# A change to a kernel

A Trainium2 kernel in Tile. Each change is traced through the code before it is run; then its result is given, and at the end why.

## The inputs

From the reference program:

~~~python
kernel_name = 'mk_seq_postln_d1_jaxref_r8_15ba76'
_drawn_inputs = setup_inputs
def setup_inputs(seed: int=0):
    np.random.seed(seed)
    _w = jnp.asarray
    def _L0_attn_setup():
        import jax, jax.numpy as jnp
        import numpy as np
        D_MODEL = 256
        N_HEADS = 16
        SEQ_LEN = 256
        BATCH = 2
        BIAS_MAX = 8.0
        def alibi_bias(n_heads, seq_len, dtype):
            pos = jnp.arange(1 - seq_len, 1, dtype=dtype)
            m = jnp.arange(1, n_heads + 1, dtype=dtype) * (BIAS_MAX / n_heads)
            slopes = 1.0 / 2.0 ** m
            return pos[None, :] * slopes[:, None]
        key = jax.random.key(seed)
        k1, k2, k3 = jax.random.split(key, 3)
        s = 1.0 / np.sqrt(D_MODEL)
        x = jax.random.normal(k1, (BATCH, SEQ_LEN, D_MODEL), dtype=jnp.float32)
        Wqkv = jax.random.normal(k2, (3 * D_MODEL, D_MODEL), dtype=jnp.float32) * s
        b_qkv = jnp.zeros((3 * D_MODEL,), dtype=jnp.float32)
        Wout = jax.random.normal(k3, (D_MODEL, D_MODEL), dtype=jnp.float32) * s
        b_out = jnp.zeros((D_MODEL,), dtype=jnp.float32)
        return {'x': x, 'Wqkv': Wqkv, 'b_qkv': b_qkv, 'Wout': Wout, 'b_out': b_out}
    _L0_attn_in = _L0_attn_setup()
    def _L0_ffn_setup():
        import jax, jax.numpy as jnp
        import numpy as np
        TOP_K = 8
        key = jax.random.key(seed)
        k0, k1, k2, k3, k4 = jax.random.split(key, 5)
        B, S, H = (1, 128, 256)
        E, I = (64, 96)
        return {'hidden_states': jax.random.normal(k0, (B, S, H), dtype=jnp.float32), 'gate_w': jax.random.normal(k1, (E, H), dtype=jnp.float32) * 0.02, 'w1': jax.random.normal(k2, (E, H, I), dtype=jnp.float32) * 0.02, 'w3': jax.random.normal(k3, (E, H, I), dtype=jnp.float32) * 0.02, 'w2': jax.random.normal(k4, (E, I, H), dtype=jnp.float32) * 0.02}
    _L0_ffn_in = _L0_ffn_setup()
    _d = {'L0_attn_x': _L0_attn_in['x'], 'L0_attn_Wqkv': _L0_attn_in['Wqkv'], 'L0_attn_b_qkv': _L0_attn_in['b_qkv'], 'L0_attn_Wout': _L0_attn_in['Wout'], 'L0_attn_b_out': _L0_attn_in['b_out'], 'L0_ffn_gate_w': _L0_ffn_in['gate_w'], 'L0_ffn_w1': _L0_ffn_in['w1'], 'L0_ffn_w3': _L0_ffn_in['w3'], 'L0_ffn_w2': _L0_ffn_in['w2']}
    _x0 = _d['L0_attn_x']
    _d['L0_attn_x'] = jax.random.normal(jax.random.fold_in(jax.random.key(seed), 1), (2, 512, 256), dtype=_x0.dtype)
    del _x0
    return _d
def setup_inputs(seed=0):
    import zlib
    import numpy as np
    out = dict(_drawn_inputs(seed))
    spreads = {'L0_attn_b_qkv': (0.0, 0.1), 'L0_attn_b_out': (0.0, 0.1)}
    factors = {'L0_ffn_gate_w': 8.0, 'L0_ffn_w1': 8.0, 'L0_ffn_w3': 8.0, 'L0_ffn_w2': 8.0}
    for name, (base, spread) in spreads.items():
        noise = np.random.default_rng([zlib.crc32(name.encode()), seed]).standard_normal(out[name].shape)
        drawn = base * np.exp(spread * noise) if base else spread * noise
        out[name] = jnp.asarray(drawn.astype(out[name].dtype))
    for name, factor in factors.items():
        out[name] = (out[name] * factor).astype(out[name].dtype)
    return out
~~~

## The kernel

This version passes the check below. Parts that the changes do not touch are left out, as marked.

~~~python
from contextlib import ExitStack
import numpy as np
import concourse.bacc as bacc
import concourse.bass as bass
import concourse.tile as tile
from concourse import mybir
from concourse._compat import with_exitstack
from concourse.bass_utils import run_bass_kernel_spmd
from concourse.masks import make_identity
F32 = mybir.dt.float32
I32 = mybir.dt.int32
AF = mybir.ActivationFunctionType
ALU = mybir.AluOpType
AX = mybir.AxisListType
PSUM = bass.MemoryType.PSUM
P = 128
B, S, D = 2, 512, 256
T = B * S
H, HD = 16, 16
HP = 32
NG = H * HP // P
NQ = S // P
W2 = 2 * P
NT = T // P
# ... lines 25 to 54 stand in the diff
    const = ctx.enter_context(tc.tile_pool(name="const", bufs=1))
    wpool = ctx.enter_context(tc.tile_pool(name="wpool", bufs=1))
    dram = ctx.enter_context(tc.tile_pool(name="dram", bufs=1, space=bass.MemoryType.DRAM))
    att = ExitStack()
    attc = att.enter_context(tc.tile_pool(name="attc", bufs=1))
    x1 = const.tile([P, NT, XW], F32, name="x1")
    tid = x1.bitcast(I32)
    xv = x.rearrange("(n p) d -> p n d", p=P)
    nc.sync.dma_start(x1[:, :NQ, :D], xv[:, :NQ, :])
    wqk_s = attc.tile([P, 2, DC, H * HP], F32, name="wqk_s")
# ... lines 65 to 82 left out
    weights = {}
    def load_weights(pool, e, **kw):
        w = pool.tile([P, 2, WW], F32, tag=kw.pop("tag", f"w{e}"), name=f"w{e}", **kw)
        nc.sync.dma_start(w, wall[e : e + 2].rearrange("e p f -> p e f"))
        weights[e], weights[e + 1] = w[:, 0, :], w[:, 1, :]
# ... lines 88 to 97 left out
    nc.gpsimd.iota(pos, pattern=[[1, S]], base=1 - S, channel_multiplier=0, allow_small_or_imprecise_dtypes=True)
    kadd = attc.tile([P, NG, S], F32, name="kadd")
    steps = attc.tile([P, S], F32, name="steps")
    nc.gpsimd.memset(steps, 1.0)
    for r in range(0, P, HP):
        part = steps[r : r + HP, :]
        nc.gpsimd.affine_select(
            out=part, in_=part, compare_op=ALU.is_ge, fill=0.0, base=-HD - 2, pattern=[[0, S]], channel_multiplier=1
        )
        nc.gpsimd.affine_select(
            out=part, in_=part, compare_op=ALU.is_ge, fill=0.0, base=CH * (HD + 1), pattern=[[1, S]], channel_multiplier=-CH
        )
# ... lines 110 to 115 stand in the diff
    nc.gpsimd.affine_select(
        out=before, in_=ones, compare_op=ALU.is_gt, fill=0.0, base=0, pattern=[[1, P]], channel_multiplier=-1
    )
    pid = const.tile([P, 1], F32, name="pid")
    nc.gpsimd.iota(pid, pattern=[[0, 1]], base=0, channel_multiplier=1, allow_small_or_imprecise_dtypes=True)
    eid = const.tile([P, E], F32, name="eid")
    nc.gpsimd.iota(eid, pattern=[[1, E]], base=0, channel_multiplier=0, allow_small_or_imprecise_dtypes=True)
    begin = const.tile([P, E], F32, name="begin")
    nc.vector.tensor_scalar(begin, eid, float(CAP), 1.0, ALU.mult, ALU.add)
# ... lines 125 to 148 stand in the diff
    qT, kT, vs, xTs_ = [], [], [], []
    for b in range(B):
        qT.append(qkv.tile([P, NG, S], F32, name=f"qT{b}"))
        kT.append(qkv.tile([P, NG, S], F32, name=f"kT{b}"))
        vs.append(qkv.tile([P, NQ, H, HP], F32, name=f"v{b}"))
        xTs_.append(qkv.tile([P, DC, S], F32, name=f"xT{b}"))
        nc.gpsimd.memset(vs[b], 0.0)
        nc.gpsimd.memset(vs[b][:, :, :, 0:1], 1.0)
    maxima = [[qkv.tile([P, 2, P], F32, name=f"maxima{h}_{n}") for n in range(3)] for h in range(2)]
    for h in range(2):
        for m in maxima[h]:
            nc.gpsimd.memset(m, 0.0)
            for a in range(2):
                late_ = m[:, a, :].rearrange("p (j r) -> p j r", r=HP)[:, :, HD + 2 : HD + 1 + NC]
                nc.gpsimd.affine_select(
                    out=late_,
                    in_=late_,
                    compare_op=ALU.is_ge,
                    fill=-1.0e9 / SCALE,
                    base=(2 * h + a) * P - CH,
# ... lines 169 to 177 stand in the diff
        stats = {}
        def turn_x(b, c):
            pt = ps_s.tile([P, S], F32, tag="ps", name=f"pxT{b}_{c}")
            for n in range(NQ):
                nc.tensor.transpose(pt[:, n * P : (n + 1) * P], x1[:, b * NQ + n, c * P : (c + 1) * P], ident)
            nc.scalar.copy(xTs_[b][:, c, :], pt)
        def residual(b):
            nc.gpsimd.tensor_tensor(
                x1[:, b * NQ : (b + 1) * NQ, :D],
                x1[:, b * NQ : (b + 1) * NQ, :D],
                bo_s.unsqueeze(1).to_broadcast([P, NQ, D]),
                ALU.add,
            )
        def query_key(b, g, t):
            pq = ps_s.tile([P, S], F32, tag="ps", name=f"pq{b}_{g}_{t}")
            for c in range(DC):
                nc.tensor.matmul(
                    pq, lhsT=wqk_s[:, t, c, g * P : (g + 1) * P], rhs=xTs_[b][:, c, :], start=(c == 0), stop=(c == DC - 1)
                )
            if t == 0:
                nc.scalar.activation(qT[b][:, g, :], pq, AF.Identity, bias=bqk_s[:, 0, g : g + 1])
            else:
                nc.vector.tensor_tensor(kT[b][:, g, :], pq, kadd[:, g, :], ALU.add)
        def value(b, n):
            pv = ps_s.tile([P, S], F32, tag="ps", name=f"pv{b}_{n}")
# ... lines 203 to 222 left out
        def scores(u, a):
            s, g, js = heads_of(u)
            b, h = blocks_[s]
            q = 2 * h + a
            n = (q + 1) * P
            m = maxima_of(s, g)
            pss = []
            for j in js:
                ps = ps_s.tile([P, S], F32, tag="ps", name=f"ps{u}_{a}_{j}")
                r = slice(j * HP, (j + 1) * HP)
                nc.tensor.matmul(
                    ps[:, :n], lhsT=qT[b][r, g, q * P : (q + 1) * P], rhs=kT[b][r, g, :n], start=True, stop=True
                )
                pss.append(ps)
            for j, ps in zip(js, pss):
                junk = sm.tile([P, S], F32, tag="neg", name=f"neg{u}_{a}_{j}", bufs=2)
                nc.vector.tensor_tensor_reduce(
                    out=junk[:, :n],
                    in0=ps[:, :n],
                    in1=mask[:, S - n :],
                    scale=-1.0,
                    scalar=BIG,
                    op0=ALU.add,
                    op1=ALU.min,
                    accum_out=m[:, a, j * HP + HD + 1 : j * HP + HD + 2],
                )
        lowered = {}
# ... lines 250 to 256 stand in the diff
            nc.vector.tensor_tensor(ql, pm[:, :W2], qT[b][:, g, h * W2 : (h + 1) * W2], ALU.add)
            lowered[s, g] = ql
        probs = {}
        def parts_of(h):
            parts = []
            for k in range(0, 2 * h, 2):
                parts.append([(k, 0, 0), (k + 1, 0, W2)])
            parts.append([(2 * h, 0, 0), (2 * h + 1, P, W2)])
            return parts
        def exponentials(u, part):
# ... lines 267 to 269 left out
            todo = parts_of(h)[part]
# ... lines 271 to 293 left out
        def values(s, g):
            b, h = blocks_[s]
            if g % 2 == 0:
                ctxs[s, g // 2] = ps_c.tile([P, 2, W2], F32, tag="pc", name=f"pc{s}_{g}")
            pc = ctxs[s, g // 2][:, g % 2, :]
            u = s * NPAIR + 2 * g
            prs = [[probs.pop((u + v, part)) for part in range(h + 1)] for v in range(2)]
            for part, todo in enumerate(parts_of(h)):
                for k, first, col in todo:
                    for j in range(4):
                        nc.tensor.matmul(
                            pc[j * HP : (j + 1) * HP, first:],
                            lhsT=vs[b][:, k, 4 * g + j, :],
                            rhs=prs[j // 2][part][:, j % 2, col : col + W2 - first],
                            start=(k == 0),
                            stop=(k == 2 * h + 1),
                        )
            if g == 0:
                raw[s] = st.tile([P, NG, W2], F32, tag="raw", name=f"raw{s}")
            nc.scalar.copy(raw[s][:, g, :], pc)
        ctxn, ctxT = {}, {}
# ... lines 315 to 321 stand in the diff
            rs = st.tile([P, H, 1], F32, tag="rs", name=f"rs{i}")
            nc.vector.reciprocal(rs, heads[:, :, 0:1])
            c_s = st.tile([P, D], F32, tag="ctx", name=f"ctx{i}")
            nc.vector.tensor_tensor(
                c_s.rearrange("p (h d) -> p h d", d=HD), heads[:, :, 1 : 1 + HD], rs.to_broadcast([P, H, HD]), ALU.mult
            )
# ... lines 328 to 334 stand in the diff
            nc.scalar.copy(cT, pm[:, :D])
            ctxT[i] = cT
# ... lines 337 to 343 stand in the diff
                )
            nc.vector.tensor_tensor(x1[:, i, :D], pm[:, :D], x1[:, i, :D], ALU.add)
            mv = st.tile([P, 2], F32, tag="mv", name=f"mv{i}")
# ... lines 347 to 365 stand in the diff
                        pm[:, c * W2 + a * P : c * W2 + (a + 1) * P], x1[:, i + a, c * P : (c + 1) * P], ident
                    )
            x1Ts[s] = st.tile([P, DC, W2], F32, tag="x1T", name=f"x1T{s}", bufs=1)
            nc.scalar.copy(x1Ts[s].rearrange("p c q -> p (c q)"), pm)
        scatters = []
# ... lines 371 to 377 stand in the diff
                        pm[:, a * E : (a + 1) * E],
                        lhsT=x1Ts[s][:, c, a * P : (a + 1) * P],
                        rhs=gate_s[:, c, :],
                        start=(c == 0),
                        stop=(c == DC - 1),
                    )
            lg = st.tile([P, 2, E], F32, tag="lg", name=f"lg{s}")
            nc.vector.tensor_copy(lg.rearrange("p q e -> p (q e)"), pm[:, : 2 * E])
            top = st.tile([P, 2, 8], F32, tag="top", name=f"top{s}")
            rest = st.tile([P, 2, E], F32, tag="rest", name=f"rest{s}")
# ... lines 388 to 402 left out
            den2 = st.tile([P, 2], F32, tag="den2", name=f"den2{s}")
            nc.vector.tensor_reduce(den2, rest, AX.X, ALU.add)
            nc.vector.tensor_scalar(den2, den2, 1e-20, None, ALU.add)
            nc.vector.reciprocal(den2, den2)
            nc.vector.tensor_tensor(
                x1[:, i : i + 2, D : D + E], rest, den2.unsqueeze(2).to_broadcast([P, 2, E]), ALU.mult
            )
        masks, tos = {}, {}
        def find_places(s):
# ... lines 412 to 418 stand in the diff
                nc.vector.tensor_tensor(seen, seen, mk[:, a, :], ALU.add)
            mine = nth[:, i : i + 2, :]
            nc.vector.tensor_copy(mine, pm[:, : 2 * E].rearrange("p (q e) -> p q e", e=E))
            place = st.tile([P, 2, E], F32, tag="place", name=f"place{s}")
            nc.vector.tensor_scalar(place, mine, float(CAP), float(1 << 16), ALU.is_ge, ALU.mult)
            nc.vector.tensor_tensor(place, place, mine, ALU.add)
            nc.vector.tensor_tensor(place, place, begin.unsqueeze(1).to_broadcast([P, 2, E]), ALU.add)
            nc.vector.tensor_tensor(place, place, mk, ALU.mult)
            p8 = st.tile([P, 2, TOPK], F32, tag="p8", name=f"p8_{s}")
# ... lines 428 to 431 left out
        def dispatch(s, first, end):
            b, h = blocks_[s]
            i = b * NQ + 2 * h
            for n in range(first, end):
                a, k = divmod(n, TOPK)
                sc = nc.gpsimd.indirect_dma_start(
                    out=xg[:, :],
                    out_offset=bass.IndirectOffsetOnAxis(ap=tos[s][:, a, k : k + 1], axis=0),
                    in_=x1[:, i + a, :],
                    in_offset=None,
                )
                tc.declare_no_dep(sc.ins, group="scatters", reason="rows of their own")
                tc.add_to_no_dep_group("scatters", sc.ins)
                scatters.append(sc)
# ... lines 446 to 504 stand in the diff
    work = exp.enter_context(tc.tile_pool(name="work", bufs=3))
    lists = exp.enter_context(tc.tile_pool(name="lists", bufs=1))
    def after_scatters(ins):
        for s in scatters:
            tc.add_manual_dep(
                ins.ins,
                s.ins.name,
                mybir.DependencyInfo(mybir.DependencyClass.Sync, mybir.DependencyReason.DATA),
                reason="reads dispatched rows",
            )
    with tc.tile_pool(name="ps_e", bufs=2, space=PSUM) as ps_e:
        pc = ps_e.tile([P, E], F32, tag="y", name="pcount")
# ... lines 517 to 529 stand in the diff
        for s in (1, 2, 4, 8, 16, 32):
            nc.vector.tensor_copy(over, upto)
            nc.vector.tensor_tensor(upto[:, s:], over[:, s:], over[:, : E - s], ALU.add)
        half = lists.tile([P, 1], F32, name="half")
        nc.vector.tensor_scalar(half, pid, float(HB), None, ALU.is_ge)
# ... lines 535 to 542 stand in the diff
            upto.unsqueeze(1).to_broadcast([P, NPS, E]),
            number.unsqueeze(2).to_broadcast([P, NPS, E]),
            ALU.is_le,
        )
        of = lists.tile([P, NPS], F32, name="of")
        nc.vector.tensor_reduce(of, past, AX.X, ALU.add)
        own = lists.tile([P, NPS, E], F32, name="own")
        nc.vector.tensor_tensor(own, past, blocks.unsqueeze(1).to_broadcast([P, NPS, E]), ALU.mult)
        ahead = lists.tile([P, NPS], F32, name="ahead")
        nc.vector.tensor_reduce(ahead, own, AX.X, ALU.add)
        nc.vector.tensor_tensor(
            own,
            eid.unsqueeze(1).to_broadcast([P, NPS, E]),
# ... lines 556 to 589 stand in the diff
        nc.vector.tensor_tensor(over, count, over, ALU.is_gt)
        some = lists.tile([P, 1], F32, name="some")
# ... lines 592 to 600 stand in the diff
            for c in range(DC):
                nc.tensor.transpose(pt[:, c * P : (c + 1) * P], xb[:, c * P : (c + 1) * P], ident)
            xT = work.tile([P, D], F32, tag="xT", name=f"xT_{n}")
            nc.vector.tensor_copy(xT, pt)
            return xT
        def gate_up(n, xT, ws, weight):
            m = P // len(ws)
            pg = ps_e.tile([P, 2 * I], F32, tag="gu", name=f"pg_{n}")
            for c in range(DC):
                for r, w in enumerate(ws):
                    nc.tensor.matmul(
                        pg[r * m : (r + 1) * m, :],
                        lhsT=xT[:, c * P + r * m : c * P + (r + 1) * m],
                        rhs=w[:, c * 2 * I : (c + 1) * 2 * I],
                        start=(c == 0),
                        stop=(c == DC - 1),
                    )
            s = work.tile([P, I], F32, tag="s", name=f"s_{n}")
            nc.scalar.activation(s, pg[:, :I], AF.Silu)
            a = work.tile([P, I], F32, tag="a", name=f"a_{n}")
            nc.vector.scalar_tensor_tensor(a, s, weight, pg[:, I:], ALU.mult, ALU.mult)
            return a
# ... lines 623 to 628 left out
        def down(n, aT, ws):
            m = P // len(ws)
            py = ps_e.tile([P, D], F32, tag="y", name=f"py_{n}")
            for r, w in enumerate(ws):
                nc.tensor.matmul(
                    py[r * m : (r + 1) * m, :],
                    lhsT=aT[:I, r * m : (r + 1) * m],
                    rhs=w[:I, DC * 2 * I :],
                    start=True,
                    stop=True,
                )
# ... lines 640 to 675 stand in the diff
        def expert_weights(pool, k, r, number_):
            w = pool.tile([P, WW], F32, tag=f"wo{r}", name=f"wo{k}_{r}")
            return weights_at(w, nc.sync.value_load(number_, min_val=0, max_val=E - 1))
# ... lines 679 to 718 stand in the diff
            rw = work.tile([P, NT], F32, tag="rw_g", name="rw_g", bufs=1)
            nc.vector.tensor_copy(rw, left[:, :, bass.DynSlice(e, 1)].rearrange("p n e -> p (n e)"))
            for i in range(NT):
# ... lines 722 to 751 stand in the diff
    w, b = np.asarray(L0_attn_Wqkv), np.asarray(L0_attn_b_qkv)
    wqkv = np.zeros((2, D, H, HP), np.float32)
    bqkv = np.zeros((2, H, HP), np.float32)
    bqkv[0, :, 0] = bqkv[1, :, HD + 1] = 1.0
    for t in range(2):
        wqkv[t, :, :, 1 : 1 + HD] = w[t * D : (t + 1) * D].T.reshape(D, H, HD)
# ... lines 758 to 776 left out
def kernel(**inputs):
    nc = bacc.Bacc("TRN2", target_bir_lowering=False, num_devices=1)
    arrays, args = {}, []
    for name, a in laid_out(**inputs).items():
        arrays[f"in_{name}_dram"] = a
        args.append(nc.dram_tensor(f"in_{name}_dram", a.shape, mybir.dt.from_np(a.dtype), kind="ExternalInput").ap())
    args.append(nc.dram_tensor("out_0_dram", (T, D), F32, kind="ExternalOutput").ap())
# ... lines 784 to 787 left out
~~~

## The check

Each version is built for the chip and then run in the instruction-level simulator with its race detector on. The run must end, and the outputs must be finite and agree with the reference within bounds. A version can fail by a data race, a semaphore race, a deadlock, NaN or inf, wrong values, a read of memory that it has not written, or a refusal by the build. The simulator fills memory that was never written with NaN and refuses most reads of bytes that still belong to an earlier tile. Tile gives a tile its slot at its first write; tiles of one tag take their slots in the order in which the code first writes them, while other ready work may be reordered; a deadlock over slots is found when the kernel is built.

## Change 1, to the kernel above

~~~diff
--- before.py
+++ after.py
@@ -25,30 +25,21 @@
 NC, CH = 8, S // 8
 DC = D // P
 E, I, TOPK = 64, 96, 8
-CAP = 2 * P
+QB = P // 4
+HB = P // 2
+FIX = P + QB
+CAP = FIX + 2 * HB
 XW = D + E + 4
 WW = DC * 2 * I + D
 EARLY = 18
 LATE = 13
-HB = P // 2
-NPS = 20
-NA = 4
+NPS = 8
+TP = T + P
+NB = 2
+NA = NB + 4
 EPS = 1e-5
 SCALE = 1.0 / HD**0.5
 BIG = 3.0e38
-def inverse_root(nc, pool, var, n, name):
-    v = pool.tile([P, n], F32, tag="nv", name=f"nv{name}")
-    nc.vector.tensor_scalar(v, var, EPS, None, ALU.add)
-    y = pool.tile([P, n], F32, tag="ny", name=f"ny{name}")
-    t = pool.tile([P, n], F32, tag="nt", name=f"nt{name}")
-    nc.vector.tensor_scalar(y.bitcast(I32), v.bitcast(I32), 1, None, ALU.logical_shift_right)
-    nc.vector.tensor_scalar(y.bitcast(I32), y.bitcast(I32), -1.0, float(0x5F3759DF), ALU.mult, ALU.add)
-    for _ in range(4):
-        nc.vector.tensor_tensor(t, y, y, ALU.mult)
-        nc.vector.tensor_tensor(t, t, v, ALU.mult)
-        nc.vector.tensor_scalar(t, t, -0.5, 1.5, ALU.mult, ALU.add)
-        nc.vector.tensor_tensor(y, y, t, ALU.mult)
-    return y
 @with_exitstack
 def block_kernel(ctx: ExitStack, tc: tile.TileContext, x, wqk, wv, bqk, slope, bv, wo, bo, gate, wall, out):
     nc = tc.nc
@@ -110,6 +101,8 @@
     for g in range(NG):
         nc.vector.scalar_tensor_tensor(kadd[:, g, :], pos, slope_s[:, g : g + 1], steps, ALU.mult, ALU.add)
         nc.vector.tensor_scalar(kadd[:, g, :], kadd[:, g, :], bqk_s[:, 1, g : g + 1], None, ALU.add)
+    eps_s = const.tile([P, 1], F32, name="eps_s")
+    nc.gpsimd.memset(eps_s, EPS)
     ones = const.tile([P, P], F32, name="ones")
     nc.gpsimd.memset(ones, 1.0)
     before = const.tile([P, P], F32, name="before")
@@ -125,24 +118,27 @@
     seen = const.tile([P, E], F32, name="seen")
     nc.gpsimd.memset(seen, 0.0)
     nth = const.tile([P, NT, E], F32, name="nth")
-    spare = const.tile([P, E], I32, name="spare")
-    nc.gpsimd.iota(spare, pattern=[[0, E]], base=T, channel_multiplier=1)
     for i in range(NT):
-        nc.gpsimd.iota(tid[:, i, D + E : XW], pattern=[[0, XW - D - E]], base=i * P, channel_multiplier=1)
-    xg = dram.tile([E * CAP + P, XW], F32, name="xg")
+        nc.gpsimd.iota(tid[:, i, D + E : XW], pattern=[[TP, XW - D - E]], base=i * P, channel_multiplier=1)
+    DUMMY = E * CAP + P
+    xg = dram.tile([DUMMY + HB, XW], F32, name="xg")
     beyond = const.tile([P, 1], F32, name="beyond")
     nc.vector.tensor_scalar(beyond, pid, float(E * CAP), None, ALU.add)
-    accs = [dram.tile([T + P, D], F32, name=f"acc{n}") for n in range(NA)]
+    acc = dram.tile([NA * TP, D], F32, name="acc")
     blank = attc.tile([P, XW], F32, name="blank")
     nc.gpsimd.memset(blank, 0.0)
+    nc.gpsimd.iota(blank.bitcast(I32)[:, D + E : XW], pattern=[[TP, XW - D - E]], base=T, channel_multiplier=1)
+    places = xg[: E * CAP, :].rearrange("(e c) f -> c e f", c=CAP)
     for r in range(0, CAP, P):
+        m = min(P, CAP - r)
         for e in range(0, E, 16):
-            nc.sync.dma_start(
-                xg[: E * CAP, :].rearrange("(e c) f -> c e f", c=CAP)[r : r + P, e : e + 16, :],
-                blank.unsqueeze(1).to_broadcast([P, 16, XW]),
-            )
+            nc.sync.dma_start(places[r : r + m, e : e + 16, :], blank[:m].unsqueeze(1).to_broadcast([m, 16, XW]))
+    nc.sync.dma_start(xg[DUMMY:, :], blank[:HB])
     for n in range(1, NA):
-        nc.scalar.dma_start(accs[n][:T, :].rearrange("(n p) d -> p n d", p=P), blank[:, :D].unsqueeze(1).to_broadcast([P, NT, D]))
+        nc.scalar.dma_start(
+            acc[n * TP : n * TP + T, :].rearrange("(n p) d -> p n d", p=P),
+            blank[:, :D].unsqueeze(1).to_broadcast([P, NT, D]),
+        )
     qkv = att.enter_context(tc.tile_pool(name="qkv", bufs=1))
     sm = att.enter_context(tc.tile_pool(name="sm", bufs=4))
     st = att.enter_context(tc.tile_pool(name="st", bufs=2))
@@ -169,9 +165,11 @@
                     pattern=[[0, P // HP], [-CH, NC - 1]],
                     channel_multiplier=1,
                 )
-    with tc.tile_pool(name="ps_s", bufs=3, space=PSUM) as ps_s, tc.tile_pool(
-        name="ps_t", bufs=2, space=PSUM
-    ) as ps_t, tc.tile_pool(name="ps_c", bufs=1, space=PSUM) as ps_c:
+    with tc.tile_pool(name="ps_s", bufs=4, space=PSUM) as ps_s, tc.tile_pool(
+        name="ps_t", bufs=1, space=PSUM
+    ) as ps_t, tc.tile_pool(name="ps_c", bufs=1, space=PSUM) as ps_c, tc.tile_pool(
+        name="ps_m", bufs=1, space=PSUM
+    ) as ps_m:
         blocks_ = [(0, 0), (0, 1), (1, 1), (1, 0)]
         NPAIR = H // 2
         tiles = [(b, q) for b in range(B) for q in range(NQ)]
@@ -250,7 +248,7 @@
         def lower(s, g):
             b, h = blocks_[s]
             m = maxima_of(s, g)
-            pm = ps_s.tile([P, S], F32, tag="ps", name=f"pmax{s}_{g}")
+            pm = ps_m.tile([P, S], F32, tag="pm", name=f"pmax{s}_{g}")
             for a in range(2):
                 nc.tensor.transpose(pm[:, a * P : (a + 1) * P], m[:, a, :], ident)
             ql = sm.tile([P, W2], F32, tag="ql", name=f"ql{s}_{g}", bufs=3)
@@ -315,7 +313,7 @@
         def normalize(s, a):
             b, h = blocks_[s]
             i = b * NQ + 2 * h + a
-            pm = ps_s.tile([P, S], F32, tag="ps", name=f"pcn{i}")
+            pm = ps_m.tile([P, S], F32, tag="pm", name=f"pcn{i}")
             for g in range(NG):
                 nc.tensor.transpose(pm[:, g * P : (g + 1) * P], raw[s][:, g, a * P : (a + 1) * P], ident)
             heads = pm.rearrange("p (h r) -> p h r", r=HP)
@@ -328,7 +326,7 @@
             ctxn[i] = c_s
         def turn_context(i):
             c_s = ctxn.pop(i)
-            pm = ps_s.tile([P, S], F32, tag="ps", name=f"pcT{i}")
+            pm = ps_m.tile([P, S], F32, tag="pm", name=f"pcT{i}")
             for c in range(DC):
                 nc.tensor.transpose(pm[:, c * P : (c + 1) * P], c_s[:, c * P : (c + 1) * P], ident)
             cT = st.tile([P, D], F32, tag="ctxT", name=f"ctxT{i}")
@@ -337,7 +335,7 @@
         def project(i):
             b, q = tiles[i]
             cT = ctxT.pop(i)
-            pm = ps_s.tile([P, S], F32, tag="ps", name=f"po{i}")
+            pm = ps_m.tile([P, S], F32, tag="pm", name=f"po{i}")
             for c in range(DC):
                 nc.tensor.matmul(
                     pm[:, :D], lhsT=cT[:, c * P : (c + 1) * P], rhs=wo_s[:, c, :], start=(c == 0), stop=(c == DC - 1)
@@ -347,19 +345,21 @@
             bn = st.tile([P, 6], F32, tag="bn", name=f"bn{i}")
             nc.vector.bn_stats(bn, x1[:, i, :D])
             nc.vector.bn_aggr(mv, bn)
-            rstd = inverse_root(nc, st, mv[:, 1:2], 1, i)
+            rstd = st.tile([P, 1], F32, tag="rstd", name=f"rstd{i}")
+            nc.scalar.activation(rstd, mv[:, 1:2], AF.Ln, bias=eps_s)
+            nc.scalar.activation(rstd, rstd, AF.Exp, scale=-0.5)
             nc.vector.tensor_scalar(x1[:, i, :D], x1[:, i, :D], mv[:, 0:1], rstd, ALU.subtract, ALU.mult)
         def keep(s):
             b, h = blocks_[s]
             i = b * NQ + 2 * h
             nc.sync.dma_start(
-                accs[0][i * P : (i + 2) * P, :].rearrange("(n p) d -> p n d", p=P), x1[:, i : i + 2, :D]
+                acc[i * P : (i + 2) * P, :].rearrange("(n p) d -> p n d", p=P), x1[:, i : i + 2, :D]
             )
         x1Ts = {}
         def turn_x1(s):
             b, h = blocks_[s]
             i = b * NQ + 2 * h
-            pm = ps_s.tile([P, S], F32, tag="ps", name=f"px1T{s}")
+            pm = ps_m.tile([P, S], F32, tag="pm", name=f"px1T{s}")
             for c in range(DC):
                 for a in range(2):
                     nc.tensor.transpose(
@@ -371,7 +371,7 @@
         def route(s):
             b, h = blocks_[s]
             i = b * NQ + 2 * h
-            pm = ps_s.tile([P, S], F32, tag="ps", name=f"pl{s}")
+            pm = ps_m.tile([P, S], F32, tag="pm", name=f"pl{s}")
             for a in range(2):
                 for c in range(DC):
                     nc.tensor.matmul(
@@ -412,7 +412,7 @@
             b, h = blocks_[s]
             i = b * NQ + 2 * h
             mk = masks.pop(s)
-            pm = ps_s.tile([P, S], F32, tag="ps", name=f"ppos{s}")
+            pm = ps_m.tile([P, S], F32, tag="pm", name=f"ppos{s}")
             for a in range(2):
                 nc.tensor.matmul(pm[:, a * E : (a + 1) * E], lhsT=before, rhs=mk[:, a, :], start=True, stop=False)
                 nc.tensor.matmul(pm[:, a * E : (a + 1) * E], lhsT=ones, rhs=seen, start=False, stop=True)
@@ -446,59 +446,53 @@
         later = {}
         def at(step, f, *args):
             later.setdefault(step, []).append((f, args))
-        def run(todo):
-            for f, args in todo:
+        for c in range(DC):
+            turn_x(0, c)
+        residual(0)
+        query_key(0, 0, 0)
+        query_key(0, 0, 1)
+        early = [(query_key, 0, g, t) for g in range(1, NG) for t in range(2)] + [(value, 0, n) for n in range(NQ)]
+        for n, (f, *args) in enumerate(early):
+            at(n // 2, f, *args)
+        more_ = [(turn_x, 1, c) for c in range(DC)] + [(query_key, 1, g, t) for g in range(NG) for t in range(2)]
+        more_ += [(value, 1, n) for n in range(NQ)]
+        for n, (f, *args) in enumerate(more_):
+            at(5 + n * 10 // len(more_), f, *args)
+        at(7, residual, 1)
+        n = len(blocks_) * NPAIR
+        LAG = 5
+        step = 0
+        while step < n + LAG + 3 or later:
+            for f, args in later.pop(step, ()):
                 f(*args)
-        n = len(blocks_) * NPAIR
-        with tc.manual_schedule(engines={nc.tensor.engine, nc.vector.engine, nc.scalar.engine}):
-            for c in range(DC):
-                turn_x(0, c)
-            residual(0)
-            query_key(0, 0, 0)
-            query_key(0, 0, 1)
-            early = [(query_key, 0, g, t) for g in range(1, NG) for t in range(2)] + [(value, 0, n) for n in range(NQ)]
-            for m, (f, *args) in enumerate(early):
-                at(m // 2, f, *args)
-            more_ = [(turn_x, 1, c) for c in range(DC)] + [(query_key, 1, g, t) for g in range(NG) for t in range(2)]
-            more_ += [(value, 1, n) for n in range(NQ)]
-            for m, (f, *args) in enumerate(more_):
-                at(5 + m * 10 // len(more_), f, *args)
-            at(7, residual, 1)
-            LAG = 3
-            step = 0
-            while step < n + LAG + 2 or later:
-                v = step - LAG
-                todo = list(range(blocks_[v // NPAIR][1] + 1)) if 0 <= v < n else []
+            w = step - 2
+            if 0 <= w < n and w % 2:
+                lower(w // NPAIR, w % NPAIR // 2)
+            v = step - LAG
+            todo = list(range(blocks_[v // NPAIR][1] + 1)) if 0 <= v < n else []
+            for a in range(2):
                 if step < n:
-                    scores(step, 0)
-                if len(todo) > 1:
-                    exponentials(v, todo.pop(0))
-                w = step - LAG - 1
-                if 0 <= w < n and w % 2:
-                    s, g = w // NPAIR, w % NPAIR // 2
-                    values(s, g)
-                    if g == NG - 1:
-                        b, h = blocks_[s]
-                        i = b * NQ + 2 * h
-                        for a in range(2):
-                            at(step + 1, normalize, s, a)
-                            at(step + 2, turn_context, i + a)
-                            at(step + 3, project, i + a)
-                        at(step + 4, keep, s)
-                        at(step + 4, turn_x1, s)
-                        at(step + 5, route, s)
-                        at(step + 6, find_places, s)
-                        for m in range(8):
-                            at(step + 6 + m // (8 if s == len(blocks_) - 1 else 1), dispatch, s, 2 * m, 2 * m + 2)
-                if step < n:
-                    scores(step, 1)
+                    scores(step, a)
                 if todo:
                     exponentials(v, todo.pop(0))
-                w = step - 1
-                if 0 <= w < n and w % 2:
-                    lower(w // NPAIR, w % NPAIR // 2)
-                run(later.pop(step, ()))
-                step += 1
+            w = step - LAG - 2
+            if 0 <= w < n and w % 2:
+                s, g = w // NPAIR, w % NPAIR // 2
+                values(s, g)
+                if g == NG - 1:
+                    b, h = blocks_[s]
+                    i = b * NQ + 2 * h
+                    for a in range(2):
+                        at(step + 1 + a, normalize, s, a)
+                        at(step + 2 + a, turn_context, i + a)
+                        at(step + 3 + a, project, i + a)
+                    at(step + 5, keep, s)
+                    at(step + 5, turn_x1, s)
+                    at(step + 6, route, s)
+                    at(step + 7, find_places, s)
+                    for m in range(8):
+                        at(step + 8 + m // (8 if s == len(blocks_) - 1 else 1), dispatch, s, 2 * m, 2 * m + 2)
+            step += 1
     att.close()
     exp = ExitStack()
     late = exp.enter_context(tc.tile_pool(name="late", bufs=LATE))
@@ -517,13 +511,11 @@
         nc.tensor.matmul(pc, lhsT=ones, rhs=seen, start=True, stop=True)
         count = lists.tile([P, E], F32, name="count")
         nc.vector.tensor_copy(count, pc)
-        used = lists.tile([P, E], I32, name="used")
-        nc.vector.tensor_scalar(used, count, pid, None, ALU.is_gt)
         over = lists.tile([P, E], F32, name="over")
         blocks = lists.tile([P, E], F32, name="blocks")
         nc.vector.memset(blocks, 0.0)
-        for j in range((CAP - P) // HB):
-            nc.vector.tensor_scalar(over, count, float(P + j * HB), None, ALU.is_gt)
+        for j in range((CAP - FIX) // HB):
+            nc.vector.tensor_scalar(over, count, float(FIX + j * HB), None, ALU.is_gt)
             nc.vector.tensor_tensor(blocks, blocks, over, ALU.add)
         upto = lists.tile([P, E], F32, name="upto")
         nc.vector.tensor_copy(upto, blocks)
@@ -535,8 +527,6 @@
         number = lists.tile([P, NPS], F32, name="number")
         nc.gpsimd.iota(number, pattern=[[2, NPS]], base=0, channel_multiplier=0, allow_small_or_imprecise_dtypes=True)
         nc.vector.tensor_scalar(number, number, half, None, ALU.add)
-        inner = lists.tile([P, 1], F32, name="inner")
-        nc.vector.scalar_tensor_tensor(inner, half, -float(HB), pid, ALU.mult, ALU.add)
         past = lists.tile([P, NPS, E], F32, name="past")
         nc.vector.tensor_tensor(
             past,
@@ -556,34 +546,36 @@
             of.unsqueeze(2).to_broadcast([P, NPS, E]),
             ALU.is_equal,
         )
-        nc.vector.tensor_tensor(past, own, count.unsqueeze(1).to_broadcast([P, NPS, E]), ALU.mult)
-        counted = lists.tile([P, NPS], F32, name="counted")
-        nc.vector.tensor_reduce(counted, past, AX.X, ALU.add)
-        place = lists.tile([P, NPS], F32, name="places")
-        nc.vector.tensor_tensor(place, number, ahead, ALU.subtract)
-        nc.vector.tensor_scalar(place, place, float(HB), inner, ALU.mult, ALU.add)
-        nc.vector.tensor_scalar(place, place, float(P), None, ALU.add)
-        usedb = lists.tile([P, NPS], F32, name="usedb")
-        nc.vector.tensor_tensor(usedb, counted, place, ALU.is_gt)
-        useds = lists.tile([P, NPS], I32, name="useds")
-        nc.vector.tensor_copy(useds, usedb)
-        used_h = [lists.tile([P, NPS], I32, name=f"used_h{r}") for r in range(2)]
-        nc.vector.tensor_scalar(used_h[1], usedb, half, None, ALU.mult)
-        nc.vector.tensor_tensor(used_h[0], useds, used_h[1], ALU.subtract)
-        nc.vector.scalar_tensor_tensor(place, of, float(CAP), place, ALU.mult, ALU.add)
-        placei = lists.tile([P, NPS], I32, name="placei")
-        nc.vector.tensor_copy(placei, place)
-        source = lists.tile([P, NPS], I32, name="source")
-        nc.gpsimd.iota(source, pattern=[[0, NPS]], base=0, channel_multiplier=1)
-        nc.vector.copy_predicated(source, useds, placei)
-        spares = lists.tile([P, NPS, 2], I32, name="spares")
-        nc.gpsimd.iota(spares, pattern=[[0, NPS * 2]], base=T, channel_multiplier=1)
+        start = lists.tile([P, NPS], F32, name="start")
+        nc.vector.tensor_tensor(start, number, ahead, ALU.subtract)
+        nc.vector.tensor_scalar(start, start, float(HB), float(FIX), ALU.mult, ALU.add)
+        nc.vector.scalar_tensor_tensor(start, of, float(CAP), start, ALU.mult, ALU.add)
+        starti = lists.tile([P, NPS], I32, name="starti")
+        nc.vector.tensor_scalar(starti, start, float(DUMMY), None, ALU.min)
         ofi = lists.tile([P, NPS], I32, name="ofi")
         nc.vector.tensor_scalar(ofi, of, float(E - 1), None, ALU.min)
+        quarter = lists.tile([P, E // 4], F32, name="quarter")
+        part4 = lists.tile([P, 1], F32, name="part4")
+        nc.vector.tensor_scalar(part4, pid, float(QB), None, ALU.is_ge)
+        for j in range(2, 4):
+            nc.vector.scalar_tensor_tensor(part4, pid, float(j * QB), part4, ALU.is_ge, ALU.add)
+        nc.gpsimd.iota(quarter, pattern=[[4, E // 4]], base=0, channel_multiplier=0, allow_small_or_imprecise_dtypes=True)
+        nc.vector.tensor_scalar(quarter, quarter, part4, None, ALU.add)
+        own4 = lists.tile([P, E // 4, E], F32, name="own4")
+        nc.vector.tensor_tensor(
+            own4,
+            eid.unsqueeze(1).to_broadcast([P, E // 4, E]),
+            quarter.unsqueeze(2).to_broadcast([P, E // 4, E]),
+            ALU.is_equal,
+        )
+        to_sum = lists.tile([P, 3], F32, name="to_sum")
+        nc.vector.tensor_scalar(to_sum[:, 0:1], part4, float(TP), float(NB * TP), ALU.mult, ALU.add)
+        for j in range(2):
+            nc.vector.tensor_scalar(to_sum[:, 1 + j : 2 + j], half, float(TP), float((NB + 2 * j) * TP), ALU.mult, ALU.add)
         nc.vector.tensor_tensor(over, blocks, upto, ALU.subtract)
         nc.vector.tensor_scalar(over, over, float(2 * NPS), 0.0, ALU.add, ALU.max)
         nc.vector.tensor_tensor(over, over, blocks, ALU.min)
-        nc.vector.tensor_scalar(over, over, float(HB), float(P), ALU.mult, ALU.add)
+        nc.vector.tensor_scalar(over, over, float(HB), float(FIX), ALU.mult, ALU.add)
         left = lists.tile([P, NT, E], F32, name="left")
         nc.vector.tensor_tensor(left, nth, over.unsqueeze(1).to_broadcast([P, NT, E]), ALU.is_ge)
         nc.vector.tensor_tensor(left, left, x1[:, :, D : D + E], ALU.mult)
@@ -592,9 +584,11 @@
         nc.vector.tensor_reduce(some, over, AX.X, ALU.max)
         extra = lists.tile([P, 1], I32, name="extra")
         nc.vector.tensor_scalar(extra, some, float(E), None, ALU.mult)
-        def load_places(e):
-            xb = work.tile([P, XW], F32, tag="xb", name=f"xb{e}", bufs=4)
-            after_scatters(nc.sync.dma_start(xb, xg[e * CAP : e * CAP + P, :]))
+        def load_places(n, rows):
+            xb = work.tile([P, XW], F32, tag="xb", name=f"xb{n}", bufs=6)
+            m = P // len(rows)
+            for r, place in enumerate(rows):
+                after_scatters(nc.sync.dma_start(xb[r * m : (r + 1) * m, :], place))
             return xb
         def turn(n, xb):
             pt = ps_e.tile([P, D], F32, tag="xT", name=f"pxT_{n}")
@@ -640,36 +634,40 @@
             y = work.tile([P, D], F32, tag="y", name=f"y_{n}")
             nc.vector.tensor_copy(y, py)
             return y
-        sums = [0]
-        def add_up(y, all_rows):
-            for rows in all_rows:
-                nc.gpsimd.indirect_dma_start(
-                    out=accs[sums[0] % NA][:, :],
-                    out_offset=bass.IndirectOffsetOnAxis(ap=rows, axis=0),
-                    in_=y,
-                    in_offset=None,
-                    compute_op=ALU.add,
-                )
-                sums[0] += 1
-        def rows_of(used_, spare_, xb):
-            nc.vector.copy_predicated(spare_, used_, xb[:, D + E : D + E + 1].bitcast(I32))
-            return spare_
-        def pair_rows(k, xb, source_k):
-            after_scatters(
-                nc.gpsimd.indirect_dma_start(
-                    out=xb,
-                    out_offset=None,
-                    in_=xg[: E * CAP, :],
-                    in_offset=bass.IndirectOffsetOnAxis(ap=source_k, axis=0),
-                )
+        adds = {}
+        def add_up(n, y, rows, sums):
+            a = nc.gpsimd.indirect_dma_start(
+                out=acc[:, :],
+                out_offset=bass.IndirectOffsetOnAxis(ap=rows, axis=0),
+                in_=y,
+                in_offset=None,
+                compute_op=ALU.add,
             )
-        def pair_weight(k, xb, own_k, used_k):
-            w = work.tile([P, 1], F32, tag="rw", name=f"rw{k}")
-            junk = work.tile([P, E], F32, tag="junk", name=f"junk{k}")
+            if n is not None:
+                tc.declare_no_dep(
+                    a.ins, group="adds", keep=[adds[s] for s in sums if s in adds], reason="rows of other sums"
+                )
+                tc.add_to_no_dep_group("adds", a.ins)
+                for name in {adds[s].name for s in sums if s in adds}:
+                    tc.add_manual_dep(
+                        a.ins,
+                        name,
+                        mybir.DependencyInfo(mybir.DependencyClass.Sync, mybir.DependencyReason.DATA),
+                        reason="adds to the same sum",
+                    )
+                for s in sums:
+                    adds[s] = a.ins
+        def own_weight(n, xb, own_):
+            w = work.tile([P, 1], F32, tag="rw", name=f"rw{n}", bufs=6)
+            junk = work.tile([P, E], F32, tag="junk", name=f"junk{n}")
             nc.vector.tensor_tensor_reduce(
-                out=junk, in0=xb[:, D : D + E], in1=own_k, scale=used_k, scalar=0.0, op0=ALU.mult, op1=ALU.add, accum_out=w
+                out=junk, in0=xb[:, D : D + E], in1=own_, scale=1.0, scalar=0.0, op0=ALU.mult, op1=ALU.add, accum_out=w
             )
             return w
+        def own_rows(n, xb, shift):
+            r = work.tile([P, 1], I32, tag="rows", name=f"rows{n}", bufs=6)
+            nc.vector.tensor_scalar(r, xb[:, D + E : D + E + 1].bitcast(I32), shift, None, ALU.add)
+            return r
         def weights_at(w, v):
             nc.sync.dma_start(w, wall[bass.DynSlice(v, 1)].rearrange("e p f -> p (e f)"))
             return w
@@ -679,40 +677,57 @@
         for e in range(EARLY, EARLY + 2 * LATE, 2):
             load_weights(late, e, tag="w")
         wo_pool = exp.enter_context(tc.tile_pool(name="wo_pool", bufs=2))
-        total = E + NPS
-        xbs, ws_of, rw_of, rows_, xTs, as_, aTs, ys = {}, {}, {}, {}, {}, {}, {}, {}
+        jobs = []
+        for j in range(E // 4):
+            jobs.append(("four", j))
+            jobs += [("one", e) for e in range(4 * j, 4 * j + 4)]
+            if j % 2:
+                jobs.append(("pair", j // 2))
+        total = len(jobs)
+        xbs, ws_of, rw_of, rows_, xTs, as_, aTs = {}, {}, {}, {}, {}, {}, {}
         def fetch(n):
-            if n < E:
-                xb = xbs[n] = load_places(n)
-                ws_of[n] = [weights[n]]
-                rw_of[n] = xb[:, D + n : D + n + 1]
-                rows_[n] = [rows_of(used[:, n : n + 1], spare[:, n : n + 1], xb)]
+            kind, k = jobs[n]
+            if kind == "one":
+                xb = load_places(n, [xg[k * CAP : k * CAP + P, :]])
+                ws_of[n] = [weights[k]]
+                rw_of[n] = xb[:, D + k : D + k + 1]
+                r = k % NB
+                rows_[n] = (xb[:, D + E + r : D + E + r + 1].bitcast(I32), [r])
+            elif kind == "four":
+                xb = load_places(n, [xg[e * CAP + P : e * CAP + FIX, :] for e in range(4 * k, 4 * k + 4)])
+                ws_of[n] = [weights[e] for e in range(4 * k, 4 * k + 4)]
+                rw_of[n] = own_weight(n, xb, own4[:, k, :])
+                rows_[n] = (own_rows(n, xb, to_sum[:, 0:1]), range(NB, NA))
             else:
-                k = n - E
-                xb = xbs[n] = work.tile([P, XW], F32, tag="xb", name=f"xbo{k}", bufs=4)
-                pair_rows(k, xb, source[:, k : k + 1])
+                firsts = [nc.sync.value_load(starti[r * HB : r * HB + 1, k : k + 1], min_val=0, max_val=DUMMY) for r in range(2)]
+                xb = load_places(n, [xg[bass.DynSlice(v, HB), :] for v in firsts])
                 ws_of[n] = [expert_weights(wo_pool, k, r, ofi[r * HB : r * HB + 1, k : k + 1]) for r in range(2)]
-                rw_of[n] = pair_weight(k, xb, own[:, k, :], usedb[:, k : k + 1])
-                rows_[n] = [rows_of(used_h[r][:, k : k + 1], spares[:, k, r : r + 1], xb) for r in range(2)]
-        for n in range(3):
+                rw_of[n] = own_weight(n, xb, own[:, k, :])
+                s = NB + 2 * (k % 2)
+                rows_[n] = (own_rows(n, xb, to_sum[:, 1 + k % 2 : 2 + k % 2]), range(s, s + 2))
+            xbs[n] = xb
+        AHEAD = 4
+        loaded = EARLY + 2 * LATE
+        for n in range(AHEAD):
             fetch(n)
         for step in range(total + 3):
-            if step + 3 < total:
-                fetch(step + 3)
+            if step + AHEAD < total:
+                fetch(step + AHEAD)
             if step < total:
-                xTs[step] = turn(step, xbs[step])
+                xTs[step] = turn(step, xbs.pop(step))
             n = step - 1
             if 0 <= n < total:
-                as_[n] = gate_up(n, xTs.pop(n), ws_of[n], rw_of[n])
+                as_[n] = gate_up(n, xTs.pop(n), ws_of[n], rw_of.pop(n))
             n = step - 2
             if 0 <= n < total:
                 aTs[n] = turn_inner(n, as_.pop(n))
             n = step - 3
             if 0 <= n < total:
-                add_up(down(n, aTs.pop(n), ws_of.pop(n)), rows_.pop(n))
-                e = n - 1 + 2 * LATE
-                if n >= EARLY and n % 2 and e < E:
-                    load_weights(late, e, tag="w")
+                add_up(n, down(n, aTs.pop(n), ws_of.pop(n)), *rows_.pop(n))
+                kind, e = jobs[n]
+                if kind == "one" and e >= EARLY and e % 2 and loaded < E:
+                    load_weights(late, loaded, tag="w")
+                    loaded += 2
         more = nc.values_load(extra[0:1, 0:1], min_val=0, max_val=E)
         with tc.For_i(0, more, 1) as e:
             w = weights_at(wo_pool.tile([P, WW], F32, tag="wo0", name="w_g"), e)
@@ -722,30 +737,31 @@
                 xT = turn(f"g{i}", x1[:, i, :])
                 a = gate_up(f"g{i}", xT, [w], rw[:, i : i + 1])
                 y = down(f"g{i}", turn_inner(f"g{i}", a), [w])
-                add_up(y, [tid[:, i, D + E : D + E + 1]])
-    exp.close()
-    with tc.tile_pool(name="fin", bufs=2) as fin:
-        for t in range(B):
+                add_up(None, y, tid[:, i, D + E : D + E + 1], [0])
+        fin = exp.enter_context(tc.tile_pool(name="fin", bufs=2))
+        for t in range(0, NT, 2):
             parts = []
-            for n in range(NA):
-                s = fin.tile([P, NQ, D], F32, tag=f"s{n}", name=f"s{t}_{n}")
-                nc.sync.dma_start(s, accs[n][t * S : (t + 1) * S, :].rearrange("(n p) d -> p n d", p=P))
+            for n in [*range(NB, NA), *range(NB)]:
+                s = fin.tile([P, 2, D], F32, tag=f"s{n}", name=f"s{t}_{n}")
+                nc.sync.dma_start(s, acc[n * TP + t * P : n * TP + (t + 2) * P, :].rearrange("(n p) d -> p n d", p=P))
+                if parts:
+                    nc.vector.tensor_tensor(parts[0], parts[0], s, ALU.add)
                 parts.append(s)
-            nc.vector.tensor_tensor(parts[0], parts[0], parts[1], ALU.add)
-            nc.vector.tensor_tensor(parts[2], parts[2], parts[3], ALU.add)
-            nc.vector.tensor_tensor(parts[0], parts[0], parts[2], ALU.add)
-            mv = fin.tile([P, NQ, 2], F32, tag="mv2", name=f"mv2_{t}")
-            for q in range(NQ):
+            mv = fin.tile([P, 2, 2], F32, tag="mv2", name=f"mv2_{t}")
+            for q in range(2):
                 bn = fin.tile([P, 6], F32, tag="bn2", name=f"bn2_{t}_{q}")
                 nc.vector.bn_stats(bn, parts[0][:, q, :])
                 nc.vector.bn_aggr(mv[:, q, :], bn)
-            rstd = inverse_root(nc, fin, mv[:, :, 1], NQ, f"o{t}")
-            o = fin.tile([P, NQ, D], F32, tag="o", name=f"o{t}")
-            for q in range(NQ):
+            rstd = fin.tile([P, 2], F32, tag="rstd2", name=f"rstd2_{t}")
+            nc.scalar.activation(rstd, mv[:, :, 1], AF.Sqrt, bias=eps_s)
+            nc.vector.reciprocal(rstd, rstd)
+            o = fin.tile([P, 2, D], F32, tag="o", name=f"o{t}")
+            for q in range(2):
                 nc.vector.tensor_scalar(
                     o[:, q, :], parts[0][:, q, :], mv[:, q, 0:1], rstd[:, q : q + 1], ALU.subtract, ALU.mult
                 )
-            nc.sync.dma_start(out[t * S : (t + 1) * S, :].rearrange("(n p) d -> p n d", p=P), o)
+            nc.sync.dma_start(out[t * P : (t + 2) * P, :].rearrange("(n p) d -> p n d", p=P), o)
+    exp.close()
 def laid_out(L0_attn_x, L0_attn_Wqkv, L0_attn_b_qkv, L0_attn_Wout, L0_attn_b_out, L0_ffn_gate_w, L0_ffn_w1, L0_ffn_w3, L0_ffn_w2):
     def c(a):
         return np.ascontiguousarray(a)
~~~

### Trace

1. Hunks in order.
 - Constants: `CAP` becomes 160+128 = 288, `NPS` 8, `TP` 1152, `NA` 6. `inverse_root` goes.
 - `eps_s` is new in `const`.
 - `spare` goes; the id columns become `i*P + p + TP*j`, j = 0..3. `xg` gains 64 dummy rows; one `acc` replaces the `accs`. `blank` gets id columns.
 - PSUM: `ps_s` 4, `ps_t` 1, `ps_c` 1, new `ps_m` 1. Seven helpers move to tag `pm`.
 - `rstd` uses Ln then Exp; `keep` writes `acc`.
 - The manual schedule becomes an ordinary trace with LAG 5.
 - The block lists shrink; `starti`, `own4`, `to_sum` are new.
 - `load_places`, `add_up`, `own_weight`, `own_rows`, the job list and `fetch` are rewritten.
 - The tail sums six parts, with `fin` inside `exp`.

2. PSUM space. A `[P, S]` fp32 tile is 2048 bytes, one bank. The allocation of `ps_t` is left out; call it k banks per slot. Before: 3 + 2k + 1 ≤ 8, so k ≤ 2. After: 4 + k + 1 + 1, at most 8. It fits either way. `pc` is `[P, 2, W2]`, also one bank.

3. Can the single `pm` slot lock up? Each helper (`lower`, `normalize`, `turn_context`, `project`, `turn_x1`, `route`, `find_places`) writes its `pm` and copies it out in the same body. No tile outlives its helper, so program order itself is a valid order for this tag.

4. The loop by hand, n = 32. Step 0 runs the queued early calls and `scores(0, a)`. Step 3 has w = 1, so `lower(0, 0)`; both of its score units were issued at steps 0 and 1. Step 5 has v = 0, so `exponentials(0, ...)`, after that lower. Step 8 has w = 1, so `values(0, 0)`; units 0 and 1 were made at steps 5 and 6. The last, w = 31, comes at step 38, inside the bound of 40; `later` carries the tail on.
 Early projections: `early` has 6 + 4 entries at steps 0..4. Pair g = 1 first scores at step 2, after its entries at steps 0 and 1 were drained. For b = 1 the 14 entries run from step 5 to 14, and the first unit of block (1, 1) is step 16.

5. Could probability tiles exceed their slots? At step w+7, units w-1 to w+2 exist, up to eight parts where h = 1. The allocation is left out. A later exponential that lacks a slot holds only its `ps_t` slot; `values` of the older pair needs `pc`, `raw` and parts already written. As other ready work may be reordered, that later work does not stand in front of its own release.

6. The normalization chain. For a = 0 the steps are +1, +2, +3; for a = 1, +2, +3, +4; `keep` and `turn_x1` are +5, `route` +6, `find_places` +7, `dispatch` +8 onward. Each producer precedes its consumer. The Ln bias is `eps_s`, memset on GpSimd before; exp(-0.5 ln(var+eps)) is the reciprocal root.

7. Is every `xg` row that is read written? `r` takes 0, 128, 256 with m = 128, 128, 32, covering 288 places in four groups of 16 experts. `xg[DUMMY:]` has 64 rows from `blank[:HB]`. Rows 18432..18559 are overflow rows from `beyond`. For an assigned half block, `start` is at most 63*288 + 160 + 64 = 18368; unassigned has `of` = 64, so at least 18432 + 160 = 18592, clipped to 18560. A 64-row slice then ends at 18624, the size. No overflow row is read.

8. Are destination rows unique within one accumulate? The Trainium skill's DMA page says that repeated rows in one indirect DMA lose additions.
 - "one": blanks carry T + c for c < 128, tokens are distinct, and the column D+E+r supplies the offset r*TP.
 - "four": the four experts share blanks T+0..31 and may share tokens, but `to_sum[:, 0:1]` sends partition quarter q to sum 2+q.
 - "pair": halves go to sums s and s+1; inside a half, places 160..223 give 32..95, and 224..287 give 96..127 and 0..31.
 All are unique. The largest index is 5*1152 + 1151 = 6911, below 6912. Spare rows were unwritten and accumulated to before too, and no output reads them.

9. Are accumulates to one sum ordered? The same page says that overlapping accumulates need a completion wait. "one" alternates sums 0 and 1, "four" takes 2..5, "pair" 2,3 or 4,5. Each add takes a Sync edge on the latest `adds[s]` for every sum it touches. Example: `pair` 0 waits on `four` 1; `four` 2 waits on `pair` 0 for 2,3 and `four` 1 for 4,5. The chains are complete.
 Then who orders the last adds before the final loads? The loop's add and the loads carry no `declare_no_dep`; the group cuts edges only between members. So ordinary tracking over `acc` applies. That tracking must retain all group writers, one 62 and one 63 included; the printed lines do not show its internals. This remains the main uncertainty, not a finding.

10. Python lookups of `weights`. Groups take 11 jobs per two j. `four` 11 is job 60, fetched at step 56, and needs experts 44..47. They are loaded after adds of one 19 (job 25, step 28) and one 21 (job 29, step 32). The last load, 62, follows one 37. No missing key. Pair 18/19's last matmul precedes the load that takes its slot.

11. The `xb` slots: fetch of s+4 may have to wait for the slot of an earlier job, such as s-2, whose id column, if it is a "one" job, is used by its add at step s+1. The blocked DMA sits on the sync queue; does that add need anything queued behind it? Its weights came earlier, so it can retire. No cycle.

12. Operands. Four-way `gate_up` writes 32 partitions at 0, 32, 64, 96; these are separate quadrants of one bank, so the interleaved `start` flags do not clear each other by the Trainium skill's PSUM page. `own_rows` adds below 2^24, exact in fp32. `number` runs 2k+half, 16 half blocks, matching `2 * NPS` in `over`; tokens at or beyond that bound go to `left`.

13. Space in the last phase: `fin` is now beside `late`. Parts: six at 2048 times 2, plus `o` 4096, near 29 KB; `late` 66560, `wpool` weights 46080, `wo_pool` 10240, `xb` 7776; the remaining visible tiles come to perhaps 42 KB. That is near 201 KB against about 212,800 bytes. The total cannot be formed exactly, since some tiles are left out. The final sum adds parts 2..5, 0, 1 into `parts[0]` once each.

14. Weighing. No certain fault appears. The riskiest new access is the accumulate into shared `acc` under the no-dependence group; `for s in sums: adds[s] = a.ins` with the Sync edges closes it among adds, and ordinary dependence should close it for the loads. The forecast is a pass, with a residual chance of a race at the final loads or a space refusal.

Verdict before the run: it passes the check (chance of passing: 75 in 100).

### Result

The version passed the check.

## Why change 1 passed

A near version failed with a data race:

~~~text
RaceCondition: Single-core race (core 0)
READ(acc_161) without proper synchronization with prior op WRITE(acc_161) that updates DMASW5_49 to 144, but this READ only waited on DMASW5_49 >= 128. Both are SDMA packets (numbered per (queue, engine) ring, over the whole run, in the order their producers registered them): prior is packet #69 on SWDGE queue 0 (qPoolDynamic) engine 0; current is packet #71 on SWDGE queue 0 (qPoolDynamic) engine 0: same ring (engine 0), but no packet from #69 up to (not including) #71 carries DMB, and a bit on the later packet itself orders nothing before it. Remedy: DMB on the earlier packet (or one between  [cut]
[cut]
~~~

From that version to this one:

~~~diff
--- before.py
+++ after.py
@@ -645,15 +645,17 @@
             )
             if n is not None:
-                tc.declare_no_dep(a.ins, group="adds", reason="other sums, or ordered by hand")
+                tc.declare_no_dep(
+                    a.ins, group="adds", keep=[adds[s] for s in sums if s in adds], reason="rows of other sums"
+                )
                 tc.add_to_no_dep_group("adds", a.ins)
-                for k in {adds[s] for s in sums if s in adds}:
+                for name in {adds[s].name for s in sums if s in adds}:
                     tc.add_manual_dep(
                         a.ins,
-                        k,
+                        name,
                         mybir.DependencyInfo(mybir.DependencyClass.Sync, mybir.DependencyReason.DATA),
                         reason="adds to the same sum",
                     )
                 for s in sums:
-                    adds[s] = a.ins.name
+                    adds[s] = a.ins
         def own_weight(n, xb, own_):
             w = work.tile([P, 1], F32, tag="rw", name=f"rw{n}", bufs=6)
~~~

The easiest place to break is `add_up`: every expert job accumulates into the one tensor `acc`, and `declare_no_dep(a.ins, group="adds", ...)` drops tracked ordering between members of that group. Rows can coincide when two adds share a sum. The Trainium skill's DMA page gives the rule: an accumulate reads its destination and writes later, so it must wait for an earlier DMA's semaphore on the same bytes; sharing a queue or engine is no substitute for that wait.

The protecting argument is `keep=[adds[s] for s in sums if s in adds]`, which exempts the last add to each of this job's sums; `adds[s] = a.ins` supplies the instruction it needs. Following `adds` from job to job covers each sum.

The near version had the same `add_manual_dep` calls by name but no `keep`. Its READ of `acc_161` on qPoolDynamic waited for `DMASW5_49 >= 128` where the prior WRITE raises it to 144: one increment of 16 short, on the same ring. The pair is likely two adds sharing a sum, since both packets are on the Pool queue while the final loads go through `nc.sync`. So the manual edge alone did not give the wait. Why it did not is not printed.

On a chip. No chip run of this version is shown, and a pass in the simulator leaves that open.

The trace in hindsight. The forecast was right. Step 9 found the place but rested it on "Each add takes a Sync edge"; the raced version had those edges too.

Step 14 is false where "with the Sync edges closes it among adds": `keep` is what the near version lacked.

Step 4 is false at "its entries at steps 0 and 1": both entries of g = 1 have n // 2 = 0, so both run at step 0.

Step 10 is false at "one 19 (job 25, step 28)": it is job 26, step 29.

The pass settles, for this checker, the doubts over the final loads and the space. Steps 2, 5 and 13 leaned on left-out allocations, and step 9 on a guess about group tracking.

To carry over. When a change puts accumulating DMAs into a no-dependence group, check that each same-sum predecessor is exempted through `keep`; in this case a manual edge by name, without `keep`, left the needed wait missing.
